# A change to a kernel

A Trainium2 kernel in Tile. Each change is traced through the code before it is run; then its result is given, and at the end why.

## The inputs

From the reference program:

~~~python
kernel_name = 'mk_adaln_d2_jaxref_r4_15f364'
~~~

The reference program's inputs, by name, type and shape:

~~~text
L0_attn_x: float32 [2, 1024, 512]
L0_attn_Wk: float32 [64, 512]
L0_attn_Wv: float32 [64, 512]
L0_attn_Wq: float32 [64, 512]
L0_attn_Wa_w: float32 [64, 512]
L0_attn_Wa_b: float32 [64]
L0_attn_lam: float32 [64]
L0_attn_norm_w: float32 [64]
L0_attn_Wo: float32 [512, 64]
L0_ffn_w_gate_up: float32 [4096, 512]
L0_ffn_w_proj: float32 [512, 2048]
L0_c: float32 [2, 512]
L0_wmod: float32 [512, 3072]
L1_attn_time_decay: float32 [512]
L1_attn_time_first: float32 [512]
L1_attn_time_mix_key: float32 [1, 1, 512]
L1_attn_time_mix_value: float32 [1, 1, 512]
L1_attn_time_mix_receptance: float32 [1, 1, 512]
L1_attn_Wk: float32 [512, 512]
L1_attn_Wv: float32 [512, 512]
L1_attn_Wr: float32 [512, 512]
L1_attn_Wo: float32 [512, 512]
L1_ffn_wq_gate: int32 [1408, 512]
L1_ffn_s_gate: float32 [1408]
L1_ffn_wq_up: int32 [1408, 512]
L1_ffn_s_up: float32 [1408]
L1_ffn_wq_down: int32 [512, 1408]
L1_ffn_s_down: float32 [512]
L1_c: float32 [2, 512]
L1_wmod: float32 [512, 3072]
~~~

## The kernel

This version passes the check below. Parts that the changes do not touch are left out, as marked.

~~~python
from contextlib import ExitStack
import concourse.bass as bass
import concourse.tile as tile
from concourse import mybir
from concourse.masks import make_identity
from concourse._compat import with_exitstack
F32 = mybir.dt.float32
BF16 = mybir.dt.bfloat16
F32R = mybir.dt.float32r
I32 = mybir.dt.int32
AF = mybir.ActivationFunctionType
ALU = mybir.AluOpType
PSUM = bass.MemoryType.PSUM
P = 128
B, S, D = 2, 1024, 512
ND = D // P
TT = 64
NC = S // TT
GT = 2
NG = NC // GT
TG = GT * TT
NTOK = GT * P
GF = 4
NTF = GF * P
LAG = 2
DS = 64
LEVELS = (1, 2, 4, 8, 16, 32)
H0 = 2048
NH0 = H0 // P
H1 = 1408
NH1 = H1 // P
DH = D // 2
MC = 64
LN_EPS = 1e-5
F32_EPS = 1.1920928955078125e-07
@with_exitstack
def block_pair_kernel(ctx: ExitStack, tc: tile.TileContext, a: dict, out: bass.AP):
    nc = tc.nc
    def pool(stack, name, bufs=1, **kw):
        return stack.enter_context(tc.tile_pool(name=name, bufs=bufs, **kw))
# ... lines 41 to 43 left out
    wts = pool(ctx, "wts")
    w0 = pool(ctx, "w0")
    qp = pool(ctx, "qp", bufs=2)
    def ct(shape, name, dt=F32, p=None):
        return (p or const).tile(shape, dt, tag=name, name=name)
# ... lines 49 to 72 left out
    for key, val in (("ln", LN_EPS), ("rms_y", 1e-6), ("rms_h", F32_EPS)):
# ... lines 74 to 77 left out
    def load_x(c0, c1):
        for b in range(B):
            nc.sync.dma_start(
                xs[b * TT:(b + 1) * TT, c0:c1, :],
                a["x"][b, c0 * TT:c1 * TT, :].rearrange("(c t) n -> t c n", t=TT),
            )
    def small_vec(src, name, cols):
        t = ct([P, cols], name)
        nc.sync.dma_start(t, src.rearrange("(c p) -> p c", p=P))
        return t
    def twice(src, name):
        t = ct([P, 1], name)
        for b in range(B):
            nc.sync.dma_start(t[b * DS:(b + 1) * DS, :], src.unsqueeze(1))
        return t
    def cond(layer):
        cT = ct([P, ND, B], f"cT{layer}")
        nc.sync.dma_start(cT, a[f"c{layer}"].rearrange("(k p) b -> p k b", p=P))
        sc = ct([P, ND, B], f"sc{layer}")
        nc.scalar.activation(sc, cT, AF.Sigmoid)
        scp = ct([P, ND, MC], f"scp{layer}")
        nc.vector.memset(scp, 0.0)
        nc.vector.tensor_mul(scp[:, :, 0:B], sc, cT)
        return scp
    def load_wmod(wmp, layer, i, eng):
        halves = []
        for s in range(2):
            wm = wmp.tile([P, ND, DH], F32, tag="wm", name=f"wm{layer}_{i}_{s}", bufs=3)
            c0 = i * D + s * DH
            eng.dma_start(
                wm, a[f"wmod{layer}"][:, c0:c0 + DH].rearrange("(k p) n -> p k n", p=P)
            )
            halves.append(wm)
        return halves
    def mod_rows(wm, psp, tag, scp, name, tmp):
        ps = psp.tile([P, D], F32, tag=tag, name=f"ps_{name}")
        for s in range(2):
            for k in range(ND):
                r = k % 2 * MC
                nc.tensor.matmul(
                    ps[r:r + MC, s * DH:(s + 1) * DH], scp[:, k, :], wm[s][:, k, :],
                    start=(k < 2), stop=(k >= 2),
                )
        rows = tmp.tile([P, D], F32, tag="mrow", name=f"mrow_{name}")
        nc.scalar.copy(rows, ps)
        return rows
    def mod_cols(rows, psp, tag, name, plus_one):
        ps = psp.tile([P, ND, B], F32, tag=tag, name=f"pc_{name}")
        for d in range(ND):
            nc.tensor.matmul(
                ps[:, d, :], rows[:, d * P:(d + 1) * P], pick[:, 0:P:TT], start=True, stop=True
            )
        t = ct([P, ND * B], name)
        nc.vector.tensor_scalar_add(t, ps.rearrange("p d b -> p (d b)"), 1.0 if plus_one else 0.0)
        return t
    def mod_gate(rows, psp, tag, name, p):
        ps = psp.tile([P, D], F32, tag=tag, name=f"pg_{name}")
        nc.tensor.matmul(ps, pick, rows, start=True, stop=True)
        g = ct([P, D], name, p=p)
        mag = work.tile([P, D], F32, tag="mag", name=f"mag_{name}")
        nc.scalar.activation(mag, ps, AF.Abs)
        nc.vector.tensor_scalar_max(mag, mag, 0.25)
        nc.vector.tensor_scalar(g, ps, 0.0, 2.0, ALU.is_ge, ALU.mult)
        nc.vector.scalar_tensor_tensor(g, g, 1.0, mag, ALU.subtract, ALU.mult)
        return g
    def norm_tokens(g, tile_of, name):
        mv = small.tile([P, GF, 2], F32, tag="mvf", name=f"mv_{name}")
        for j in range(GF):
            st = small.tile([P, 6], F32, tag="st", name=f"st_{name}_{j}")
# ... lines 147 to 149 left out
        xns = []
# ... lines 151 to 156 left out
        return xns
    def modulated(xns, pt_of, ht_of, layer, parts, name):
        for d in range(ND):
            pt = pt_of([P, GF, B, TT], f"pt_{name}_{d}")
            for j in range(GF):
                nc.tensor.transpose(
                    pt[:, j].rearrange("p b t -> p (b t)"), xns[j][:, d * P:(d + 1) * P], ident
                )
            if len(parts) == 1:
                htv = parts[0][:, d]
                ht = htv.rearrange("p (j b t) -> p j b t", j=GF, b=B)
            else:
                ht = ht_of([P, GF, B, TT], f"ht_{name}_{d}")
                htv = ht.rearrange("p j b t -> p (j b t)")
            for b in range(B):
                k = d * B + b
                nc.scalar.activation(
                    ht[:, :, b], pt[:, :, b], AF.Identity,
                    scale=mods[f"cb{layer}"][:, k:k + 1], bias=mods[f"sb{layer}"][:, k:k + 1],
                )
            if len(parts) == 2:
                hh, hl = parts
                nc.scalar.copy(hh[:, d], htv)
                eng = nc.vector if d % 2 else nc.gpsimd
                eng.tensor_tensor(hl[:, d], htv, hh[:, d].bitcast(F32), ALU.subtract)
    def residual(c, po, rs, gate, name):
        t = work.tile([P, D], F32, tag="res", name=f"res_{name}_{c}")
        if rs is None:
            nc.vector.tensor_tensor(t, po, gate, ALU.mult)
        else:
            nc.vector.scalar_tensor_tensor(t, po, rs, gate, ALU.mult, ALU.mult)
        nc.gpsimd.tensor_tensor(x[c], x[c], t, ALU.add)
    def rsqrt(src, count, key, n, name):
        r = small.tile([P, n], F32, tag=f"irms_{key}", name=f"rs_{name}")
        nc.vector.tensor_scalar(r, src, 1.0 / count, eps[key], ALU.mult, ALU.add)
        nc.gpsimd.tensor_tensor(r, r, mhalf.to_broadcast([P, n]), ALU.pow)
        return r
    mods = {}
    with ExitStack() as la:
        wgu = [
            wts.tile([P, ND, 2, 4 * P], F32R, tag=f"wa{s}", name=f"wgu{s}") for s in range(4)
# ... lines 198 to 235 left out
        def both(to, weights, moving, start=True, stop=True, **kw):
            for b in range(B):
                rows = slice(b * DS, (b + 1) * DS)
                nc.tensor.matmul(
                    to[rows], weights[rows], moving[rows], start=start, stop=stop, **kw
                )
        def project(g):
            mv = small.tile([P, GT, 2], F32, tag="mv", name=f"mv_a_{g}")
            for j in range(GT):
                st = small.tile([P, 6], F32, tag="st", name=f"st_a_{g}_{j}")
# ... lines 246 to 248 left out
            off = small.tile([P, GT], F32, tag="off", name=f"off_a_{g}")
            nc.vector.scalar_tensor_tensor(off, mv[:, :, 0], -1.0, rstd, ALU.mult, ALU.mult)
            xns = []
            for j in range(GT):
                xn = work.tile([P, D], F32, tag="xn", name=f"xn_a_{g}_{j}", bufs=2)
# ... lines 254 to 257 left out
            hT = proj.tile([P, ND, GT, B, TT], F32, tag="hT", name=f"hTa_{g}")
            for d0 in range(0, ND, 2):
                pt = ps_p.tile([P, 2, GT, B, TT], F32, tag="pp", name=f"pt_a_{g}_{d0}")
# ... lines 261 to 273 left out
            pk = ps_p.tile([P, 3, TG], F32, tag="pp", name=f"pk_{g}")
# ... lines 275 to 282 left out
            sq = proj.tile([P, 2, TG], F32, tag="kqsq", name=f"kqsq_{g}")
            nc.scalar.activation(sq, pk[:, 0:2, :], AF.Square)
            al = proj.tile([P, TG], F32, tag="al", name=f"al_{g}", bufs=2)
            nc.scalar.activation(al, pk[:, 2, :], AF.Tanh, scale=0.5, bias=wab)
            nc.scalar.activation(al, al, AF.Exp, scale=clog, bias=clog)
            pv = ps_p.tile([P, GT, DS], F32, tag="pp", name=f"pv_{g}")
# ... lines 289 to 294 left out
            v = scan.tile([P, GT, DS], F32, tag="v", name=f"v_{g}")
            nc.scalar.copy(v, pv)
            pn = ps_p.tile([P, 2, B], F32, tag="pp", name=f"pn_{g}")
            for i in range(2):
                nc.tensor.matmul(pn[:, i, :], sq[:, i, :], bcols, start=True, stop=True)
            rt = small.tile([P, 2 * B], F32, tag="rt", name=f"rt_{g}")
            nc.vector.tensor_scalar_max(rt, pn.rearrange("p i b -> p (i b)"), 1e-24)
            nc.gpsimd.tensor_tensor(rt, rt, mhalf.to_broadcast([P, 2 * B]), ALU.pow)
            rb = proj.tile([P, 2 * B, DS], F32, tag="rb", name=f"rb_{g}")
            nc.scalar.copy(rb, rt.unsqueeze(2).to_broadcast([P, 2 * B, DS]))
            pr = ps_p.tile([P, 2, TG], F32, tag="pp", name=f"pr_{g}")
# ... lines 306 to 310 left out
            rn = proj.tile([P, 2, TG], F32, tag="rn", name=f"rn_{g}")
            nc.scalar.copy(rn, pr)
            kqr = proj.tile([P, 3, TG], F32, tag="kqr", name=f"kqr_{g}", bufs=2)
# ... lines 314 to 316 left out
        def pairs(g, kqr, al, v):
# ... lines 318 to 320 left out
            kl = pair.tile([P, GT, TT], F32, tag="kl", name=f"kl_{g}", bufs=2)
# ... lines 322 to 325 left out
            pd = ps_g.tile([P, GT, TT], F32, tag="pg", name=f"pd_{g}")
# ... lines 327 to 332 left out
            for h in LEVELS:
                nb = TT // (2 * h)
                ps = ps_g.tile([P, GT, 3, TT // 2], F32, tag="pg", name=f"pg_{g}_{h}")
# ... lines 336 to 358 left out
                nxt = pair.tile([P, GT * nb], F32, tag=f"tot{h}", name=f"tot_{g}_{h}")
                nc.vector.tensor_tensor(nxt, tv[:, :, 0], tv[:, :, 1], ALU.mult)
                tot = nxt
            atot = scan.tile([P, GT], F32, tag="atot", name=f"atot_{g}")
            nc.vector.tensor_copy(atot, tot)
            pe = ps_g.tile([P, GT, 2, TT], F32, tag="pg", name=f"pe_{g}")
# ... lines 365 to 367 left out
            kem = scan.tile([P, GT, 2, TT], F32, tag="kem", name=f"kem_{g}")
            nc.scalar.copy(kem, pe)
            im = pair.tile([P, GT, TT], F32, tag="im", name=f"im_{g}")
# ... lines 371 to 373 left out
            pm2 = ps_g.tile([P, GT, TT], F32, tag="pg", name=f"pm2_{g}")
            for j in range(GT):
                both(pm2[:, j], gmv[:, j, 0], kem[:, j, 1])
            m2 = pair.tile([P, GT, TT], F32, tag="m2", name=f"m2_{g}")
            nc.scalar.copy(m2, pm2)
            pse = ps_g.tile([P, GT, TT], F32, tag="pg", name=f"pse_{g}")
            for j in range(GT):
                both(pse[:, j], m2[:, j], im[:, j])
            inv = scan.tile([P, GT, TT], F32, tag="inv", name=f"inv_{g}")
# ... lines 383 to 385 left out
        def surprise(pe, name):
            t = "_t" if name[-1] == "t" else ""
            sq = step.tile([P, DS], F32, tag=f"sq{t}", name=f"sq_{name}")
            err = step.tile([P, 1], F32, tag=f"err{t}", name=f"err_{name}")
            th = step.tile([P, 1], F32, tag=f"th{t}", name=f"th_{name}")
            nc.scalar.activation(sq, pe, AF.Square, accum_out=err)
            nc.scalar.activation(th, err, AF.Tanh, scale=0.5 / (1.0 + 1e-6))
            return th
        def twice_residual(pu, th, w, name):
            z = "_t" if name[-1] == "t" else ""
            t = step.tile([P, DS], F32, tag=f"rt{z}", name=f"rt_{name}")
            nc.vector.scalar_tensor_tensor(t, w, -2.0, pu, ALU.mult, ALU.add)
            r = step.tile([P, DS], F32, tag=f"r{z}", name=f"r_{name}")
            nc.vector.scalar_tensor_tensor(r, pu, th, t, ALU.mult, ALU.add)
            return r
        def chunk_in(j, ops, name):
            gbv, kqd, kem, inv, atot, v = ops
            h = state[0]
            be = ps_u.tile([P, 2, DS], F32, tag="u", name=f"u_{name}")
            nc.tensor.matmul(
                be, ident, v[:, j].unsqueeze(1).to_broadcast([P, 2, DS]), start=True, stop=True
            )
            for i in range(2):
                both(be[:, i], kqd[:, i, j], h, start=False, skip_group_check=True)
            return be[:, 0], be[:, 1]
        def chunk_out(j, ops, w, yT, ysq, name):
            gbv, kqd, kem, inv, atot, v = ops
            h = state[0]
            ph = ps_c.tile([P, DS], F32, tag="c", name=f"ph_{name}")
            both(ph, kem[:, j, 0], w)
            hn = step.tile([P, DS], F32, tag="h", name=f"h_{name}")
            nc.vector.scalar_tensor_tensor(hn, h, atot[:, j:j + 1], ph, ALU.mult, ALU.add)
            state[0] = hn
            py = ps_o.tile([P, TT], F32, tag="o", name=f"py_{name}")
# ... lines 420 to 425 left out
        def delta_chunk(c, j, ops, yT, ysq):
            gbv, kqd, kem, inv, atot, v = ops
            pu, pe = chunk_in(j, ops, f"{c}")
            b0 = step.tile([P, DS], F32, tag="b0", name=f"b0_{c}")
            nc.vector.tensor_copy(b0, pu)
            pw = ps_c.tile([P, DS], F32, tag="c", name=f"pw_{c}")
            both(pw, inv[:, j], b0)
            wa = step.tile([P, DS], F32, tag="wa", name=f"wa_{c}")
# ... lines 434 to 437 left out
            pd = ps_c.tile([P, DS], F32, tag="c", name=f"pd_{c}")
            both(pd, inv[:, j], r)
            w = step.tile([P, DS], F32, tag="w", name=f"w_{c}")
            nc.vector.scalar_tensor_tensor(w, pd, 0.5, wa, ALU.mult, ALU.add)
            dw = step.tile([P, DS], F32, tag="dw", name=f"dw_{c}")
# ... lines 443 to 447 left out
            for t, to in ((r, miss), (w, size)):
                sq = step.tile([P, DS], F32, tag="sq_t", name=f"sq_{c}_{to.name}")
                nc.scalar.activation(sq, t, AF.Square, accum_out=to[:, c:c + 1])
        def general_chunk(c, j, ops, yT, ysq, gp):
            gbv, kqd, kem, inv, atot, v = ops
            pu, pe = chunk_in(j, ops, f"{c}_g")
            be0 = gp.tile([P, 2, DS], F32, tag="b0", name=f"b0_{c}_g")
            w = gp.tile([P, DS], F32, tag="w", name=f"w_{c}_g")
# ... lines 456 to 458 left out
            with tc.For_i(0, TT):
                be = ps_u.tile([P, 2, DS], F32, tag="u", name=f"u_{c}_s")
# ... lines 461 to 465 left out
                pd = ps_c.tile([P, DS], F32, tag="c", name=f"pd_{c}_s")
# ... lines 467 to 469 left out
        def attention_out(g, yT, ysq, name):
            pss = ps_o.tile([P, GT], F32, tag="o", name=f"pssy_{name}")
            for j in range(GT):
                both(pss[:, j:j + 1], ysq[:, j], ones)
            r = rsqrt(pss, DS, "rms_y", GT, f"y_{name}")
            for j in range(GT):
                po = ps_o.tile([P, D], F32, tag="o", name=f"poa_{name}_{j}")
                both(po, yT[:, j], wo)
                residual(GT * g + j, po, r[:, j:j + 1], mods["ga0"], "a")
        def scan_all(chunk, p, name):
            h = p.tile([P, DS], F32, tag="h", name=f"h_init{name}")
            nc.vector.memset(h, 0.0)
            state[0] = h
            for g in range(NG):
# ... lines 484 to 486 left out
                yT = scan.tile([P, GT, TT], F32, tag="yT", name=f"yT_{g}{name}")
                ysq = scan.tile([P, GT, TT], F32, tag="ysq", name=f"ysq_{g}{name}")
# ... lines 489 to 494 left out
        for key, i, eng in (("sa0", 0, nc.sync), ("ca0", 1, nc.scalar)):
# ... lines 496 to 502 left out
        nc.scalar.activation(clog, clog, AF.Exp, scale=-1.0)
# ... lines 504 to 514 left out
        def ternary(dst, src, psp, tag, name):
            def qt(tag):
                return qp.tile([P, 512], BF16, tag=tag, name=f"{tag}_{name}")
            st = qp.tile([P, 512], F32, tag="qst", name=f"qst_{name}")
# ... lines 519 to 523 left out
            pm = psp.tile([P, 512], F32, tag=tag, name=f"pm_{name}")
# ... lines 525 to 536 left out
        later = [(0, n) for n in ("ga0", "sb0", "cb0", "gb0")]
# ... lines 538 to 552 left out
        def quantize(n):
            for d, s in blocks[:n]:
                ternary(
                    wgu[s % 4][:, d, s // 4, :],
                    a["wgu"][d * P:(d + 1) * P, s * 512:(s + 1) * 512], ps_q, "q", f"gu{d}_{s}",
                )
            del blocks[:n]
# ... lines 560 to 562 left out
        held = ct([P, 1], "held", p=w0a)
        nc.vector.tensor_reduce(held, miss, mybir.AxisListType.X, ALU.add)
        pf = ps_q.tile([1, 1], F32, tag="q", name="pf")
        nc.tensor.matmul(pf, held, ones, start=True, stop=True)
# ... lines 567 to 580 left out
        wpp = pool(ctx, "wpp")
        wp = [wpp.tile([P, 4, D], F32R, tag=f"wp{s}", name=f"wp{s}") for s in range(4)]
        misc = pool(ctx, "ps_mm", bufs=4, space=PSUM)
        ps_o = pool(la, "ps_o", bufs=1, space=PSUM)
        ffn = work = pool(la, "ffn", bufs=2)
        def ffn_norm(g):
            return norm_tokens(g, lambda j: ffn.tile(
                [P, D], F32, tag="xnf", name=f"xn_f_{g}_{j}", bufs=GF
            ), f"f_{g}")
        def ffn_parts(g, xns):
            hh = ffn.tile([P, ND, NTF], F32R, tag="hh", name=f"hh_{g}", bufs=1)
            hl = ffn.tile([P, ND, NTF], F32R, tag="hl", name=f"hl_{g}", bufs=1)
            modulated(
                xns, lambda shape, n: misc.tile(shape, F32, tag="gu", name=n),
                lambda shape, n: ffn.tile(shape, F32, tag="ht", name=n), "0", (hh, hl), f"f_{g}",
            )
            return hh, hl
        def ternary_ffn(g, parts, between):
            acc = ffn.tile([P, NTF], F32, tag="acc", name=f"acc_{g}", bufs=1)
            pos = [
                ps_o.tile([P, D], F32, tag=f"po{j}", name=f"pof_{g}_{j}") for j in range(GF)
            ]
            def project_out(i, *hs):
                for z, part in enumerate(hs):
                    for j in range(GF):
                        nc.tensor.matmul(
                            pos[j], part[:, j * P:(j + 1) * P], wp[i // 4][:, i % 4, :],
                            start=(i == 0 and z == 0), stop=(i == NH0 - 1 and z == 1),
                        )
            hs = []
            for i in range(NH0):
                if g == 0:
                    ternary(
                        wp[i // 4][:, i % 4, :], a["wp"][i * P:(i + 1) * P, :], misc, "gu", f"p{i}"
                    )
                gu = []
                for s in range(2):
                    o = misc.tile([P, NTF], F32, tag="gu", name=f"gu_{g}_{i}_{s}")
                    n = 0
                    for d in range(ND):
                        for part in parts:
                            nc.tensor.matmul(
                                o, wgu[i // 4][:, d, s, (i % 4) * P:(i % 4 + 1) * P],
                                part[:, d],
                                start=(n == 0), stop=(n == 2 * ND - 1),
                            )
                            n += 1
                    gu.append(o)
                sg = ffn.tile([P, NTF], F32, tag="sg", name=f"sg_{g}_{i}")
                nc.scalar.activation(sg, gu[0], AF.Sigmoid)
                nc.vector.tensor_tensor(sg, gu[0], sg, ALU.mult)
                h = sg
                nc.vector.tensor_tensor(h, gu[1], sg, ALU.mult)
                h1 = ffn.tile([P, NTF], F32R, tag="h0h", name=f"h0h_{g}_{i}", bufs=LAG + 1)
                nc.scalar.copy(h1, h)
                h2 = ffn.tile([P, NTF], F32R, tag="h0l", name=f"h0l_{g}_{i}", bufs=LAG + 1)
                nc.gpsimd.tensor_tensor(h2, h, h1.bitcast(F32), ALU.subtract)
                if i == 0:
                    nc.scalar.activation(acc, h, AF.Square)
                else:
                    hq = ffn.tile([P, NTF], F32, tag="hq", name=f"hq_{g}_{i}", bufs=1)
                    nc.scalar.activation(hq, h, AF.Square)
                    nc.gpsimd.tensor_tensor(acc, acc, hq, ALU.add)
                hs.append((h1, h2))
                if i >= LAG:
                    project_out(i - LAG, *hs[i - LAG])
                between(i)
            for i in range(NH0 - LAG, NH0):
                project_out(i, *hs[i])
            pss = misc.tile([P, GF], F32, tag="gu", name=f"pssf_{g}")
            for j in range(GF):
                nc.tensor.matmul(
                    pss[:, j:j + 1], acc[:, j * P:(j + 1) * P], ones, start=True, stop=True
                )
            r = rsqrt(pss, H0, "rms_h", GF, f"h_{g}")
            for j in range(GF):
                residual(GF * g + j, pos[j], r[:, j:j + 1], mods["gb0"], "f")
        parts = ffn_parts(0, ffn_norm(0))
        for g in range(NC // GF):
            later = []
            def between(i):
                if g + 1 < NC // GF:
                    if i == NH0 - 4:
                        later.append(ffn_norm(g + 1))
                    if i == NH0 - 1:
                        later.append(ffn_parts(g + 1, later.pop()))
            ternary_ffn(g, parts, between)
            parts = later[0] if later else None
    HS = 4
    NS = -(-NH1 // HS)
    nsq = NS * ND * 2 + NH1
    isize = ct([P, nsq], "isize")
    nc.vector.memset(isize, 0.0)
    zp = ct([P, 1], "zp")
    nc.vector.memset(zp, -128.0)
    zero = ct([P, 1], "zero")
    nc.vector.memset(zero, 0.0)
    def set_width(s):
        return min(HS, NH1 - s * HS)
    def gate_up(s, dt=F32R, name=""):
        return wts.tile([P, ND, 2, HS * P], dt, tag=f"wa{s}", name=f"wi{s}{name}")
    def down(s, dt=F32R, name=""):
        n = set_width(s)
        if s == NS - 1:
            return ffn.tile([P, n, D], dt, tag="wd", name=f"wdi{s}{name}", bufs=1)
        return wpp.tile([P, n, D], dt, tag=f"wp{s * 3}", name=f"wdi{s}{name}")
    def to_float(t, src, stage, col, junk, name):
        n = t.shape[-1]
        st = stage()[:, 0:n]
        nc.sync.dma_start(st, src)
        nc.scalar.activation(t, st, AF.Identity, bias=zp)
        if junk is not None:
            nc.scalar.activation(
                junk[:, 0:n], t.bitcast(F32), AF.Square, accum_out=isize[:, col:col + 1]
            )
    def convert_gate_up(s, t, stage, junk=None):
        n = set_width(s) * P
        for d in range(ND):
            for z, key in enumerate(("wq_gate", "wq_up")):
                to_float(
                    t[:, d, z, 0:n], a[key][d * P:(d + 1) * P, s * HS * P:s * HS * P + n],
                    stage, (s * ND + d) * 2 + z, junk, f"g{s}_{d}_{z}",
                )
    def convert_down(i, wdi, stage, junk=None):
        to_float(
            wdi[i // HS][:, i % HS], a["wq_down"][i * P:(i + 1) * P, :], stage,
            NS * ND * 2 + i, junk, f"d{i}",
        )
    def int_parts(g, xns, split, name, pt_of, ht_of):
        if split and g % 2:
            hp = wts.tile([P, 2, ND, NTF], F32R, tag="wa3", name=f"hp_{g}{name}")
            hps = [hp[:, z] for z in range(2)]
        else:
            hps = [
                wpp.tile(
                    [P, ND, NTF], F32R if split else F32, tag=f"wp{1 + z}", name=f"hp_{g}_{z}{name}"
                ) for z in range(1 + split)
            ]
        modulated(xns, pt_of, ht_of, "1", hps, f"i_{g}{name}")
        return hps
    wgi, wkvr = [], []
    for s, key in enumerate(("wk1", "wv1", "wr1", "wo1")):
        if s < NS:
            wgi.append(gate_up(s))
        t = wpp.tile([P, ND, D], F32, tag=f"wp{s}", name=f"w1_{key}")
        nc.sync.dma_start(t, a[key].rearrange("(k p) n -> p k n", p=P))
        wkvr.append(t)
    wo1 = wkvr.pop()
    HB = 2 * B
    with ExitStack() as lr:
        pw = pool(lr, "ps_pw", bufs=2, space=PSUM)
        at = pool(lr, "at", bufs=1)
        work = at
        tmix = ct([P, 3, ND], "tmix", p=at)
        for i, n in enumerate(("mk", "mv", "mr")):
            nc.sync.dma_start(tmix[:, i, :], a[n].rearrange("(c p) -> p c", p=P))
        pos = ct([P, ND], "wpos", p=at)
        nc.sync.dma_start(pos, a["td"].rearrange("(c p) -> p c", p=P))
        nc.scalar.activation(pos, pos, AF.Exp)
        decay = ct([P, ND], "decay", p=at)
        nc.vector.tensor_scalar_mul(decay, pos, -1.0)
        first = ct([P, ND], "first", p=at)
        nc.sync.dma_start(first, a["tf"].rearrange("(c p) -> p c", p=P))
        nfirst = ct([P, ND], "nfirst", p=at)
        nc.vector.tensor_scalar_mul(nfirst, first, -1.0)
        dec = ct([P, ND, B, TG + 1], "dec", p=at)
        nc.vector.tensor_copy(
            dec, decay.unsqueeze(2).unsqueeze(3).to_broadcast([P, ND, B, TG + 1])
        )
        nc.vector.memset(dec[:, :, :, 0:1], -2e38)
        s1z = [ct([P, HB, TG + 1], f"s1_{z}", p=at) for z in range(2)]
        for z in range(2):
            nc.gpsimd.memset(s1z[z][:, :, 0:1], 0.0)
        kvt = wts.tile([P, 4 * HS * P * 2], F32, tag="wa3", name="kvt")
        nk, nv = HB * (TG + 1), HB * TG
        keys, vals, recs = [], [], []
        for z in range(2):
            o = z * (nk + 2 * nv)
            keys.append(kvt[:, o:o + nk].rearrange("p (r t) -> p r t", r=HB))
            vals.append(kvt[:, o + nk:o + nk + nv].rearrange("p (r t) -> p r t", r=HB))
            recs.append(
                kvt[:, o + nk + nv:o + nk + 2 * nv].rearrange("p (r t) -> p r t", r=HB)
            )
            nc.gpsimd.memset(keys[z][:, :, 0:1], -1e38)
        stage = kvt[:, 2 * (nk + 2 * nv):2 * (nk + 2 * nv) + HS * P].bitcast(I32)
        hlast = [None]
        mlast, ndlast = [None, None], [None, None]
        def front(g):
            mv = small.tile([P, GT, 2], F32, tag="mv", name=f"mv_w_{g}")
            for j in range(GT):
                st = small.tile([P, 6], F32, tag="st", name=f"st_w_{g}_{j}")
                nc.vector.bn_stats(st, x[GT * g + j])
                nc.vector.bn_aggr(mv[:, j, :], st)
            rstd = rsqrt(mv[:, :, 1], 1.0, "ln", GT, f"w_{g}")
            off = small.tile([P, GT], F32, tag="off", name=f"off_w_{g}")
            nc.vector.scalar_tensor_tensor(off, mv[:, :, 0], -1.0, rstd, ALU.mult, ALU.mult)
            xns = []
            for j in range(GT):
                xn = qp.tile([P, D], F32, tag="qst", name=f"xn_w_{g}_{j}")
                nc.scalar.activation(
                    xn, x[GT * g + j], AF.Identity, scale=rstd[:, j:j + 1], bias=off[:, j:j + 1]
                )
                xns.append(xn)
            hT = at.tile([P, ND * B, TG + 1], F32, tag="hT", name=f"hT_w_{g}", bufs=2)
            if g == 0:
                nc.vector.memset(hT[:, :, 0:1], 0.0)
            else:
                nc.gpsimd.tensor_copy(hT[:, :, 0:1], hlast[0][:, :, TG:TG + 1])
            hlast[0] = hT
            for d0 in range(0, ND, 2):
                pt = misc.tile([P, 2, GT, B, TT], F32, tag="gu", name=f"pt_w_{g}_{d0}")
                for e in range(2):
# ... lines 793 to 798 left out
                    for b in range(B):
                        k = d * B + b
                        nc.scalar.activation(
                            hT[:, k, 1:TG + 1].rearrange("p (j t) -> p j t", j=GT), pt[:, e, :, b],
                            AF.Identity,
                            scale=mods["ca1"][:, k:k + 1], bias=mods["sa1"][:, k:k + 1],
                        )
            diff = at.tile([P, ND * B, TG], F32, tag="diff", name=f"diff_{g}")
            nc.vector.tensor_tensor(diff, hT[:, :, 1:TG + 1], hT[:, :, 0:TG], ALU.subtract)
            for i in range(3):
                xm = []
                for d, tag in enumerate(("q_ab", "q_sg", "q_sc", "q_m")):
                    t = qp.tile([P, B, TG], F32, tag=tag, name=f"xm_{g}_{i}_{d}")
# ... lines 812 to 817 left out
                for z in range(2):
                    ps = misc.tile([P, HB, TG], F32, tag="gu", name=f"pkvr_{g}_{i}_{z}")
# ... lines 820 to 827 left out
                    if i == 0:
                        if g:
                            nc.gpsimd.tensor_copy(
                                keys[z][:, :, 0:1], mlast[z][:, :, TG:TG + 1]
                            )
                        nc.scalar.copy(keys[z][:, :, 1:TG + 1], ps)
                    elif i == 1:
                        nc.scalar.copy(vals[z], ps)
                    else:
                        nc.scalar.activation(recs[z], ps, AF.Exp, scale=-1.0)
        def flat(t):
            return t.rearrange("p r t -> p (r t)")
        def recurrence(g, z, rw):
            k, v, ez = keys[z], vals[z], recs[z]
            name = f"{g}_{z}"
            m = at.tile([P, HB, TG + 1], F32, tag="m", name=f"m_{name}", bufs=2)
            nc.vector.tensor_tensor_scan(
                flat(m), dec[:, 2 * z:2 * z + 2].rearrange("p c b t -> p (c b t)"), flat(k),
                zero, ALU.add, ALU.max,
            )
            dd = at.tile([P, HB, TG], F32, tag="dd", name=f"dd_{name}", bufs=2)
            nc.vector.tensor_tensor(dd, m[:, :, 0:TG], k[:, :, 1:TG + 1], ALU.subtract)
            mlast[z] = m
            s1 = s1z[z]
            sv = at.tile([P, 2, HB, TG + 1], F32, tag="sv", name=f"sv_{name}")
            ee = at.tile([P, 2, HB, TG], F32, tag="ee", name=f"ee_{name}")
            s2 = sv[:, 1, :, 1:TG + 1]
            if g:
                nc.gpsimd.tensor_copy(sv[:, :, :, 0:1], ndlast[z][:, :, :, TG:TG + 1])
            else:
                nc.gpsimd.memset(sv[:, :, :, 0:1], 0.0)
            for to, sign, bias in (
                (s2, 1.0, decay), (s1[:, :, 1:TG + 1], -1.0, pos),
                (ee[:, 1], 1.0, nfirst), (dd, -1.0, first),
            ):
                for c in range(2):
                    rows = slice(c * B, (c + 1) * B)
                    nc.scalar.activation(
                        to[:, rows], dd[:, rows], AF.Relu, scale=sign,
                        bias=bias[:, 2 * z + c:2 * z + c + 1],
                    )
                nc.scalar.activation(to, to, AF.Exp, scale=-1.0)
            nc.vector.tensor_tensor(sv[:, 0, :, 1:TG + 1], s2, v, ALU.mult)
            nd = at.tile([P, 2, HB, TG + 1], F32, tag="nd", name=f"nd_{name}", bufs=2)
            for n in range(2):
                nc.vector.tensor_tensor_scan(
                    flat(nd[:, n]), flat(s1), flat(sv[:, n]), zero, ALU.mult, ALU.add
                )
            ndlast[z] = nd
            nc.vector.tensor_tensor(ee[:, 0], ee[:, 1], v, ALU.mult)
            o = nd[:, :, :, 0:TG]
            nc.vector.tensor_tensor(
                o, o, dd.unsqueeze(1).to_broadcast([P, 2, HB, TG]), ALU.mult
            )
            nc.vector.tensor_tensor(o, o, ee, ALU.add)
            num, den = o[:, 0], o[:, 1]
            nc.vector.scalar_tensor_tensor(den, ez, 1.0, den, ALU.add, ALU.mult)
            nc.vector.reciprocal(den, den)
            nc.vector.tensor_tensor(
                rw[:, 2 * z:2 * z + 2].rearrange("p c b t -> p (c b) t"), num, den, ALU.mult
            )
        def rwkv_out(g, rw):
            for j in range(GT):
                po = pw.tile([P, D], F32, tag="pw", name=f"pow_{g}_{j}")
                for c in range(ND):
                    for b in range(B):
                        nc.tensor.matmul(
                            po[b * TT:(b + 1) * TT], rw[:, c, b, j * TT:(j + 1) * TT],
                            wo1[:, c, :], start=(c == 0), stop=(c == ND - 1),
                        )
                residual(GT * g + j, po, None, mods["ga1"], "w")
        front(0)
        hsg = ct([P, NH1], "hsgate")
        nc.sync.dma_start(hsg, a["s_gate"].rearrange("(c p) -> p c", p=P))
        nc.vector.tensor_scalar_mul(hsg, hsg, 0.5)
        sprod = ct([P, NH1], "sprod")
        nc.sync.dma_start(sprod, a["s_up"].rearrange("(c p) -> p c", p=P))
        nc.vector.tensor_mul(sprod, sprod, hsg)
        gb1 = mods["gb1"]
        sdn = w0.tile([P, D], F32, tag="gb0", name="sdn")
        nc.sync.dma_start(sdn, a["s_down"].unsqueeze(0).to_broadcast([P, D]))
        nc.vector.tensor_mul(gb1, gb1, sdn)
        for g in range(NG):
            rw = at.tile([P, ND, B, TG], F32, tag="rw", name=f"rw_{g}")
            for z in range(2):
                recurrence(g, z, rw)
            if g + 1 < NG:
                front(g + 1)
            rwkv_out(g, rw)
            if g < NS:
                junk = at.tile([P, HS * P], F32, tag="junk", name=f"junk_{g}")
                convert_gate_up(g, wgi[g], lambda: stage, junk)
        xn2 = [
            at.tile([P, 2, D], F32, tag="hT", name=f"xn_i_{j}", bufs=2) for j in range(2)
        ]
        parts = int_parts(
            0, norm_tokens(0, lambda j: xn2[j // 2][:, j % 2], "i_0"), True, "",
            lambda shape, n: misc.tile(shape, F32, tag="gu", name=n),
            lambda shape, n: qp.tile(shape, F32, tag="qst", name=n),
        )
        wdi = [down(0)]
        for i in range(HS):
            junk = at.tile([P, HS * P], F32, tag="junk", name=f"junk_d{i}")
            convert_down(
                i, wdi, (lambda: stage) if i % 2 else
                (lambda: w0.tile([P, D], I32, tag="gb0", name="ist_d")), junk
            )
    lf = ExitStack()
    ps_o = pool(lf, "ps_o1", bufs=1, space=PSUM)
    ffn = pool(lf, "ffn1", bufs=2)
    def int_stage():
        return ffn.tile([P, D], I32, tag="ist", name="ist", bufs=3)
    def gu_tile(shape, n):
        return misc.tile(shape, F32, tag="gu", name=n)
    def ht_tile(shape, n):
        return ffn.tile(shape, F32, tag="ht", name=n)
    def int_norm(g, name):
        return norm_tokens(g, lambda j: ffn.tile(
            [P, D], F32, tag="xnf", name=f"xn_i_{g}_{j}{name}", bufs=GF
        ), f"i_{g}{name}")
    def int_out(g, pos, name):
        for j in range(GF):
            c = GF * g + j
            o = ffn.tile([P, D], F32, tag="oi", name=f"oi_{c}{name}", bufs=GF)
# ... lines 952 to 960 left out
    def int_ffn(g, parts, wgi, wdi, between, name):
        pos = [
            ps_o.tile([P, D], F32, tag=f"po{j}", name=f"poi_{g}_{j}{name}") for j in range(GF)
        ]
        last_part = len(parts) - 1
        def project_out(i, *hs):
            for z, part in enumerate(hs):
                for j in range(GF):
                    nc.tensor.matmul(
                        pos[j], part[:, j * P:(j + 1) * P], wdi[i // HS][:, i % HS, :],
                        start=(i == 0 and z == 0), stop=(i == NH1 - 1 and z == last_part),
                    )
        def project_last(i, *hs):
            for j in range(GF):
                for z, part in enumerate(hs):
                    nc.tensor.matmul(
                        pos[j], part[:, j * P:(j + 1) * P], wdi[i // HS][:, i % HS, :],
                        start=False, stop=(z == last_part),
                    )
        hs = []
        for i in range(NH1):
            gu = []
            for s in range(2):
                o = misc.tile([P, NTF], F32, tag="gu", name=f"gui_{g}_{i}_{s}{name}")
# ... lines 985 to 991 left out
            th = ffn.tile([P, NTF], F32, tag="th", name=f"th_{g}_{i}{name}", bufs=LAG + 2)
# ... lines 993 to 996 left out
            if last_part:
                h1 = ffn.tile([P, NTF], F32R, tag="h0h", name=f"h1h_{g}_{i}", bufs=LAG + 1)
                nc.scalar.copy(h1, h)
                h2 = ffn.tile([P, NTF], F32R, tag="h0l", name=f"h1l_{g}_{i}", bufs=LAG + 1)
# ... lines 1001 to 1011 left out
    NF = NC // GF
    wdi += [down(s) for s in range(1, NS)]
    for g in range(NF):
        later = []
        def between(i):
            if g == 0 and i + HS < NH1:
                junk = ffn.tile([P, D], F32, tag="ist", name=f"junk_e{i}", bufs=3)
                convert_down(i + HS, wdi, int_stage, junk)
            if g + 1 < NF:
                if i == NH1 - 5:
                    later.append(int_norm(g + 1, ""))
                if i == NH1 - 3:
                    later.append(int_parts(
                        g + 1, later.pop(), True, "", gu_tile, ht_tile
                    ))
        int_ffn(g, parts, wgi, wdi, between, "")
        parts = later[0] if later else None
# ... lines 1029 to 1031 left out
    pf = misc.tile([1, 1], F32, tag="gu", name="pfi")
# ... lines 1033 to 1051 left out
_SRC = {
# ... lines 1053 to 1069 left out
def kernel(**inputs):
# ... lines 1071 to 1075 left out
    for short, (name, transposed) in _SRC.items():
# ... lines 1077 to 1083 left out
        args[short] = nc.dram_tensor(
            f"in_{short}", v.shape, mybir.dt.from_np(v.dtype), kind="ExternalInput"
        ).ap()
    out = nc.dram_tensor("out_0", (B, S, D), F32, kind="ExternalOutput").ap()
# ... lines 1088 to 1092 left out
~~~

## The check

Each version is built for the chip and then run in the instruction-level simulator with its race detector on. The run must end, and the outputs must be finite and agree with the reference within bounds. A version can fail by a data race, a semaphore race, a deadlock, NaN or inf, wrong values, a read of memory that it has not written, or a refusal by the build. The simulator fills memory that was never written with NaN and refuses most reads of bytes that still belong to an earlier tile. Tile gives a tile its slot at its first write; tiles of one tag take their slots in the order in which the code first writes them, while other ready work may be reordered; a deadlock over slots is found when the kernel is built.

## Change 1, to the kernel above

~~~diff
--- before.py
+++ after.py
@@ -655,102 +655,70 @@
             r = rsqrt(pss, H0, "rms_h", GF, f"h_{g}")
             for j in range(GF):
                 residual(GF * g + j, pos[j], r[:, j:j + 1], mods["gb0"], "f")
-        parts = ffn_parts(0, ffn_norm(0))
-        for g in range(NC // GF):
-            later = []
-            def between(i):
-                if g + 1 < NC // GF:
-                    if i == NH0 - 4:
-                        later.append(ffn_norm(g + 1))
-                    if i == NH0 - 1:
-                        later.append(ffn_parts(g + 1, later.pop()))
-            ternary_ffn(g, parts, between)
-            parts = later[0] if later else None
-    HS = 4
-    NS = -(-NH1 // HS)
-    nsq = NS * ND * 2 + NH1
-    isize = ct([P, nsq], "isize")
-    nc.vector.memset(isize, 0.0)
-    zp = ct([P, 1], "zp")
-    nc.vector.memset(zp, -128.0)
-    zero = ct([P, 1], "zero")
-    nc.vector.memset(zero, 0.0)
-    def set_width(s):
-        return min(HS, NH1 - s * HS)
-    def gate_up(s, dt=F32R, name=""):
-        return wts.tile([P, ND, 2, HS * P], dt, tag=f"wa{s}", name=f"wi{s}{name}")
-    def down(s, dt=F32R, name=""):
-        n = set_width(s)
-        if s == NS - 1:
-            return ffn.tile([P, n, D], dt, tag="wd", name=f"wdi{s}{name}", bufs=1)
-        return wpp.tile([P, n, D], dt, tag=f"wp{s * 3}", name=f"wdi{s}{name}")
-    def to_float(t, src, stage, col, junk, name):
-        n = t.shape[-1]
-        st = stage()[:, 0:n]
-        nc.sync.dma_start(st, src)
-        nc.scalar.activation(t, st, AF.Identity, bias=zp)
-        if junk is not None:
-            nc.scalar.activation(
-                junk[:, 0:n], t.bitcast(F32), AF.Square, accum_out=isize[:, col:col + 1]
-            )
-    def convert_gate_up(s, t, stage, junk=None):
-        n = set_width(s) * P
-        for d in range(ND):
-            for z, key in enumerate(("wq_gate", "wq_up")):
-                to_float(
-                    t[:, d, z, 0:n], a[key][d * P:(d + 1) * P, s * HS * P:s * HS * P + n],
-                    stage, (s * ND + d) * 2 + z, junk, f"g{s}_{d}_{z}",
-                )
-    def convert_down(i, wdi, stage, junk=None):
-        to_float(
-            wdi[i // HS][:, i % HS], a["wq_down"][i * P:(i + 1) * P, :], stage,
-            NS * ND * 2 + i, junk, f"d{i}",
-        )
-    def int_parts(g, xns, split, name, pt_of, ht_of):
-        if split and g % 2:
-            hp = wts.tile([P, 2, ND, NTF], F32R, tag="wa3", name=f"hp_{g}{name}")
-            hps = [hp[:, z] for z in range(2)]
-        else:
-            hps = [
-                wpp.tile(
-                    [P, ND, NTF], F32R if split else F32, tag=f"wp{1 + z}", name=f"hp_{g}_{z}{name}"
-                ) for z in range(1 + split)
-            ]
-        modulated(xns, pt_of, ht_of, "1", hps, f"i_{g}{name}")
-        return hps
-    wgi, wkvr = [], []
-    for s, key in enumerate(("wk1", "wv1", "wr1", "wo1")):
-        if s < NS:
-            wgi.append(gate_up(s))
-        t = wpp.tile([P, ND, D], F32, tag=f"wp{s}", name=f"w1_{key}")
-        nc.sync.dma_start(t, a[key].rearrange("(k p) n -> p k n", p=P))
-        wkvr.append(t)
-    wo1 = wkvr.pop()
-    HB = 2 * B
-    with ExitStack() as lr:
-        pw = pool(lr, "ps_pw", bufs=2, space=PSUM)
-        at = pool(lr, "at", bufs=1)
-        work = at
-        tmix = ct([P, 3, ND], "tmix", p=at)
+        HS = 4
+        NS = -(-NH1 // HS)
+        nsq = NS * ND * 2 + NH1
+        isize = ct([P, nsq], "isize")
+        nc.vector.memset(isize, 0.0)
+        zp = ct([P, 1], "zp")
+        nc.vector.memset(zp, -128.0)
+        zero = ct([P, 1], "zero")
+        nc.vector.memset(zero, 0.0)
+        def set_width(s):
+            return min(HS, NH1 - s * HS)
+        def gate_up(s, dt=F32R, name=""):
+            return wts.tile([P, ND, 2, HS * P], dt, tag=f"wa{s}", name=f"wi{s}{name}")
+        def down(s, dt=F32R, name=""):
+            n = set_width(s)
+            if s == NS - 1:
+                return ffn.tile([P, n, D], dt, tag="wd", name=f"wdi{s}{name}", bufs=1)
+            return wpp.tile([P, n, D], dt, tag=f"wp{s * 3}", name=f"wdi{s}{name}")
+        def to_float(t, src, stage, col, junk, name):
+            n = t.shape[-1]
+            st = stage()[:, 0:n]
+            nc.sync.dma_start(st, src)
+            nc.scalar.activation(t, st, AF.Identity, bias=zp)
+            if junk is not None:
+                nc.scalar.activation(
+                    junk[:, 0:n], t.bitcast(F32), AF.Square, accum_out=isize[:, col:col + 1]
+                )
+        def convert_gate_up(s, t, stage, junk=None):
+            n = set_width(s) * P
+            for d in range(ND):
+                for z, key in enumerate(("wq_gate", "wq_up")):
+                    to_float(
+                        t[:, d, z, 0:n], a[key][d * P:(d + 1) * P, s * HS * P:s * HS * P + n],
+                        stage, (s * ND + d) * 2 + z, junk, f"g{s}_{d}_{z}",
+                    )
+        def convert_down(i, wdi, stage, junk=None):
+            to_float(
+                wdi[i // HS][:, i % HS], a["wq_down"][i * P:(i + 1) * P, :], stage,
+                NS * ND * 2 + i, junk, f"d{i}",
+            )
+        def int_parts(g, xns, split, name, pt_of, ht_of):
+            if split and g % 2:
+                hp = wts.tile([P, 2, ND, NTF], F32R, tag="wa3", name=f"hp_{g}{name}")
+                hps = [hp[:, z] for z in range(2)]
+            else:
+                hps = [
+                    wpp.tile(
+                        [P, ND, NTF], F32R if split else F32, tag=f"wp{1 + z}", name=f"hp_{g}_{z}{name}"
+                    ) for z in range(1 + split)
+                ]
+            modulated(xns, pt_of, ht_of, "1", hps, f"i_{g}{name}")
+            return hps
+        wgi, wkvr = [], []
+        for s, key in enumerate(("wk1", "wv1", "wr1", "wo1")):
+            if s < NS:
+                wgi.append(gate_up(s))
+            t = wpp.tile([P, ND, D], F32, tag=f"wp{s}", name=f"w1_{key}")
+            nc.sync.dma_start(t, a[key].rearrange("(k p) n -> p k n", p=P))
+            wkvr.append(t)
+        wo1 = wkvr.pop()
+        HB = 2 * B
+        tmix = ct([P, 3, ND], "tmix")
         for i, n in enumerate(("mk", "mv", "mr")):
             nc.sync.dma_start(tmix[:, i, :], a[n].rearrange("(c p) -> p c", p=P))
-        pos = ct([P, ND], "wpos", p=at)
-        nc.sync.dma_start(pos, a["td"].rearrange("(c p) -> p c", p=P))
-        nc.scalar.activation(pos, pos, AF.Exp)
-        decay = ct([P, ND], "decay", p=at)
-        nc.vector.tensor_scalar_mul(decay, pos, -1.0)
-        first = ct([P, ND], "first", p=at)
-        nc.sync.dma_start(first, a["tf"].rearrange("(c p) -> p c", p=P))
-        nfirst = ct([P, ND], "nfirst", p=at)
-        nc.vector.tensor_scalar_mul(nfirst, first, -1.0)
-        dec = ct([P, ND, B, TG + 1], "dec", p=at)
-        nc.vector.tensor_copy(
-            dec, decay.unsqueeze(2).unsqueeze(3).to_broadcast([P, ND, B, TG + 1])
-        )
-        nc.vector.memset(dec[:, :, :, 0:1], -2e38)
-        s1z = [ct([P, HB, TG + 1], f"s1_{z}", p=at) for z in range(2)]
-        for z in range(2):
-            nc.gpsimd.memset(s1z[z][:, :, 0:1], 0.0)
         kvt = wts.tile([P, 4 * HS * P * 2], F32, tag="wa3", name="kvt")
         nk, nv = HB * (TG + 1), HB * TG
         keys, vals, recs = [], [], []
@@ -765,6 +733,7 @@
         stage = kvt[:, 2 * (nk + 2 * nv):2 * (nk + 2 * nv) + HS * P].bitcast(I32)
         hlast = [None]
         mlast, ndlast = [None, None], [None, None]
+        home = []
         def front(g):
             mv = small.tile([P, GT, 2], F32, tag="mv", name=f"mv_w_{g}")
             for j in range(GT):
@@ -781,12 +750,12 @@
                     xn, x[GT * g + j], AF.Identity, scale=rstd[:, j:j + 1], bias=off[:, j:j + 1]
                 )
                 xns.append(xn)
-            hT = at.tile([P, ND * B, TG + 1], F32, tag="hT", name=f"hT_w_{g}", bufs=2)
+            hp, tag, bufs = home or (at, "hT", 2)
+            hT = hp.tile([P, ND * B, TG + 1], F32, tag=tag, name=f"hT_w_{g}", bufs=bufs)
             if g == 0:
                 nc.vector.memset(hT[:, :, 0:1], 0.0)
             else:
-                nc.gpsimd.tensor_copy(hT[:, :, 0:1], hlast[0][:, :, TG:TG + 1])
-            hlast[0] = hT
+                nc.gpsimd.tensor_copy(hT[:, :, 0:1], hlast[0])
             for d0 in range(0, ND, 2):
                 pt = misc.tile([P, 2, GT, B, TT], F32, tag="gu", name=f"pt_w_{g}_{d0}")
                 for e in range(2):
@@ -803,7 +772,13 @@
                             AF.Identity,
                             scale=mods["ca1"][:, k:k + 1], bias=mods["sa1"][:, k:k + 1],
                         )
-            diff = at.tile([P, ND * B, TG], F32, tag="diff", name=f"diff_{g}")
+            if g == 0:
+                hlast[0] = ct([P, ND * B, 1], "hcol")
+                nc.gpsimd.tensor_copy(hlast[0], hT[:, :, TG:TG + 1])
+            else:
+                hlast[0] = hT[:, :, TG:TG + 1]
+            tag = "hl" if home else "diff"
+            diff = hp.tile([P, ND * B, TG], F32, tag=tag, name=f"diff_{g}", bufs=1)
             nc.vector.tensor_tensor(diff, hT[:, :, 1:TG + 1], hT[:, :, 0:TG], ALU.subtract)
             for i in range(3):
                 xm = []
@@ -835,6 +810,44 @@
                         nc.scalar.copy(vals[z], ps)
                     else:
                         nc.scalar.activation(recs[z], ps, AF.Exp, scale=-1.0)
+        def front_early():
+            home[:] = (ffn, "hh", 1)
+            front(0)
+        parts = ffn_parts(0, ffn_norm(0))
+        for g in range(NC // GF):
+            later = []
+            def between(i):
+                if g + 1 < NC // GF:
+                    if i == NH0 - 4:
+                        later.append(ffn_norm(g + 1))
+                    if i == NH0 - 1:
+                        later.append(ffn_parts(g + 1, later.pop()))
+                elif i == NH0 - 1:
+                    front_early()
+            ternary_ffn(g, parts, between)
+            parts = later[0] if later else None
+    with ExitStack() as lr:
+        home[:] = ()
+        pw = pool(lr, "ps_pw", bufs=2, space=PSUM)
+        at = pool(lr, "at", bufs=1)
+        work = at
+        pos = ct([P, ND], "wpos", p=at)
+        nc.sync.dma_start(pos, a["td"].rearrange("(c p) -> p c", p=P))
+        nc.scalar.activation(pos, pos, AF.Exp)
+        decay = ct([P, ND], "decay", p=at)
+        nc.vector.tensor_scalar_mul(decay, pos, -1.0)
+        first = ct([P, ND], "first", p=at)
+        nc.sync.dma_start(first, a["tf"].rearrange("(c p) -> p c", p=P))
+        nfirst = ct([P, ND], "nfirst", p=at)
+        nc.vector.tensor_scalar_mul(nfirst, first, -1.0)
+        dec = ct([P, ND, B, TG + 1], "dec", p=at)
+        nc.vector.tensor_copy(
+            dec, decay.unsqueeze(2).unsqueeze(3).to_broadcast([P, ND, B, TG + 1])
+        )
+        nc.vector.memset(dec[:, :, :, 0:1], -2e38)
+        s1z = [ct([P, HB, TG + 1], f"s1_{z}", p=at) for z in range(2)]
+        for z in range(2):
+            nc.gpsimd.memset(s1z[z][:, :, 0:1], 0.0)
         def flat(t):
             return t.rearrange("p r t -> p (r t)")
         def recurrence(g, z, rw):
@@ -896,7 +909,6 @@
                             wo1[:, c, :], start=(c == 0), stop=(c == ND - 1),
                         )
                 residual(GT * g + j, po, None, mods["ga1"], "w")
-        front(0)
         hsg = ct([P, NH1], "hsgate")
         nc.sync.dma_start(hsg, a["s_gate"].rearrange("(c p) -> p c", p=P))
         nc.vector.tensor_scalar_mul(hsg, hsg, 0.5)
~~~

### Trace

1. The hunks in order.
 - The loop `for g in range(NC // GF)` and `parts = ffn_parts(0, ffn_norm(0))` move down, below `front`.
 - The block from `HS = 4` to `HB = 2 * B` moves up, into the scope of `la`. It touches `isize`, `zp`, `zero`, the helper functions, `wgi` (tags `wa0` to `wa2`) and the `w1_*` loads (tags `wp0` to `wp3`).
 - `tmix` moves from `at` to `const`. `wpos`, `decay`, `first`, `nfirst`, `dec` and `s1z` move down but stay in `at`.
 - `kvt` (tag `wa3`) and its two memsets now precede the FFN loop.
 - `front` takes its pool and tag from `home`: either `(ffn, "hh", 1)` or `(at, "hT", 2)`. `diff` uses tag `hl` or `diff`.
 - `hlast` becomes a column, `hcol` for g = 0 and a slice of `hT` later.
 - `front_early` runs at `i == NH0 - 1` of the last FFN group. The old `front(0)` call goes.

2. Names in the moved block. `front` mentions `at`, which is bound only under `lr`. The line `hp, tag, bufs = home or (at, "hT", 2)` short-circuits, since `home[:] = (ffn, "hh", 1)` is non-empty during the early call. Later `home[:] = ()` makes it fall back, and `at` is bound by the time any `front(g + 1)` runs. `ffn` is still the pool of `la` at the early call. The Python names hold.

3. Sizes in the borrowed slots. `hT` needs 8 × 129 × 4 = 4128 bytes per partition, and `hh` holds 4 × 512 × 4 = 8192. `diff` needs 8 × 128 × 4 = 4096 in `hl`, also 8192. Both fit. `hcol` adds 32 bytes and `tmix` 64 bytes (48, padded to a multiple of 32) to `const`; this growth is small.

4. `hcol`: is it written before its first read? At g = 0, `nc.gpsimd.tensor_copy(hlast[0], hT[:, :, TG:TG + 1])` stands after the activations that fill columns 1 to 128. At g = 1, `nc.gpsimd.tensor_copy(hT[:, :, 0:1], hlast[0])` reads it. At g ≥ 2 the slice belongs to the previous `hT`, and `bufs=2` lets old and new coexist. Tile tracks both dependencies, so this place is closed.

5. `kvt` in tag `wa3`. The old holder is `wgu[3]`, whose tile was filled by `quantize` through `wgu[s % 4]`. Some of those lines are left out, but the printed calls stand before the moved block. The new first write of `kvt` is `nc.gpsimd.memset(keys[z][:, :, 0:1], -1e38)`, placed before the FFN matmuls that read `wgu[i // 4]` for i = 12 to 15 in both groups. Does that make a cycle? The memset must wait for the last `wgu[3]` reader, at g = 1, i = 15. Those matmuls read `parts` and `wgu`, and nothing of `kvt`. Other ready work, such as the GpSimd subtraction for `h2`, may be scheduled past the waiting memset. `front_early` needs `kvt`, but it follows the i = 15 gate matmuls. On the stated slot rules this one resolves: late, with no circle.

6. `wgi` in `wa0` to `wa2`. NH1 = 1408 / 128 = 11, so NS = 3 and `gate_up(s)` is called for s = 0, 1, 2. Calling `tile()` takes no slot. Their first writes are in `convert_gate_up`, after the FFN loop in code, so the order against `wgu[0..2]` is kept.

7. The `w1_*` tiles in `wp0` to `wp3`. `pool(ctx, "wpp")` has `bufs=1`, one slot per tag. Two tiles compete first for each tag: `wp[s]`, made by `wp = [wpp.tile([P, 4, D], F32R, tag=f"wp{s}", ...)]`, and `w1_wk1`, `w1_wv1`, `w1_wr1`, `w1_wo1`. Which is first written first?
 - `wp[s]` gets its slot at its first write, not at that list. Its writes are in `ternary_ffn`, under `if g == 0:`, through `ternary(wp[i // 4][:, i % 4, :], a["wp"]..., misc, "gu", f"p{i}")`. For i = 0 this fills `wp[0]`, for i = 4 `wp[1]`, for i = 8 `wp[2]`, for i = 12 `wp[3]`.
 - All lines between the creation of `wp` and the moved block are printed. They define `ffn_norm`, `ffn_parts` and `ternary_ffn` and call none of them, so no write of `wp` precedes the block.
 - The moved block executes `t = wpp.tile([P, ND, D], F32, tag=f"wp{s}", ...)` and at once `nc.sync.dma_start(t, a[key].rearrange(...))`. Its source is a DRAM input and the slot is empty.
 Before the change the whole FFN loop, with the writes and reads of `wp`, stood above these loads, and the loads took the slots second. After it, `w1_wk1` is the first tile written under `wp0`, and likewise for the other three tags.

8. When does `w1_wk1` leave `wp0`? Its release follows its last reader. `wkvr` holds `wk1`, `wv1` and `wr1`, and `wo1` is the popped one. The matmul lines of `front` that read `wkvr` are left out, so the exact reads in `front` cannot be quoted. The printed code does decide `wo1`: `rwkv_out` has `nc.tensor.matmul(po[...], rw[:, c, b, ...], wo1[:, c, :], ...)`, run for g = 0 through NG - 1 = 7. So tag `wp3` settles the matter without unseen lines.

9. Following `wp3` by hand.
 - `w1_wo1` is loaded first and holds the only slot of `wp3`.
 - In FFN group 0 at i = 12, `ternary` must write `wp[3]`; it waits for the release of `w1_wo1`.
 - That release waits for `rwkv_out(7)`, which reads `rw_7`, written by `recurrence(7, z, rw)` from `keys`, `vals` and `recs`.
 - `front(7)` normalises `x[14]` and `x[15]`, as `nc.vector.bn_stats(st, x[GT * g + j])` shows. Those tiles were last updated by `residual(GF * g + j, pos[j], ...)` in FFN group 3.
 - Even `front(0)` reads `x[0]`, which group 0 updates from `pos[0]`. `pos[0]` is complete only after `project_out(15, ...)`, whose matmul reads `wp[15 // 4]` = `wp[3]`.
 So `wp[3]` waits on `w1_wo1`, `w1_wo1` waits on the RWKV output, and that waits on `x` from an FFN that needs `wp[3]`. The circle is complete.

10. Can reordering break it? Tiles of one tag are first written in the order in which the code writes them, so `wp[3]` cannot be moved ahead of `w1_wo1`. Reordering other ready work leaves the four edges in place. No second slot exists, because the pool has `bufs=1` and neither `tile()` call gives `bufs`.

11. The remaining place is PSUM tag `gu`, with `bufs=4`, shared by the FFN, `front` and `pssf`. `front_early` stands before the last two `project_out` calls and `pss`, and its tiles are drained by ScalarE into `hT`, `keys`, `vals` and `recs`. No further circle shows here, though part of `front` is left out.

12. Weighing. The borrowed `hh` and `hl` slots, `hcol` and `kvt` close. The early loads into `wp0` to `wp3` do not: at least `wp3` gives a slot circle on every schedule, found when the kernel is built, before any value is computed. The forecast is a deadlock.

Verdict before the run: it deadlocks (chance of passing: 4 in 100).

### Result

The version deadlocked.

~~~text
DeadlockException: Deadlock detected!
Tile sdn_9602 (needed by I-9603, InstDMACopy from kernel.py::920) is waiting for a slot of tag 'gb0' of pool 'w0' (bufs=1); all of that tag's slots are held by gb0_957.
Tile kvt_6417 (needed by I-6418, InstMemset from kernel.py::732) is waiting for a slot of tag 'wa3' of pool 'wts' (bufs=1); all of that tag's slots are held by wgu3_101.
Tile wp0_6383 (needed by I-6509, InstTensorTensor from kernel.py::536) is waiting for a slot of tag 'wp0' (without tag= or offset=, a tile's tag is its name) of pool 'wpp' (bufs=1); all of that tag's slots are held by w1_wk1_6403.
Tile q_ab_p4_6699 (needed by I-6700, InstActivation from kernel.py::521) is waiting for a slot of tag 'q_ab' of pool 'qp' (bufs=2); all of that tag's slots are held by q_ab_p2_6587, q_ab_p3_6643.
Tile q_sg_p4_6701 (needed by I-6702, InstActivation from kernel.py::523) is waiting for a slot of tag 'q_sg' of pool 'qp' (bufs=2); all of that tag's slots are held by q_sg_p2_6589, q_sg_p3_6645.
Tile qst_p6_6809 (needed by I-6810, InstDMACopy from kernel.py::519) is waiting for a slot of tag 'qst' of pool 'qp' (bufs=2); all of that tag's slots are held by qst_p4_6697, qst_p5_6753.
Tile xn_f_2_0_7955 (needed by I-7956, InstTensorScalarPtr from kernel.py::153) is waiting for a slot of tag 'xnf' of pool 'ffn' (bufs=4); all of that tag's slots are held by xn_f_1_0_7217, xn_f_1_1_7219, xn_f_1_2_7221, xn_f_1_3_7223.
Tile q_m_p2_6596 (needed by I-6597, InstTensorScalarPtr from kernel.py::530) is waiting for a slot of tag 'q_m' of pool 'qp' (bufs=2); all of that tag's slots are held by q_m_p0_6502, q_m_p1_6548.
Tile q_d_p2_6599 (needed by I-6600, InstTensorTensor from kernel.py::533) is waiting for a slot of tag 'q_d' of pool 'qp' (bufs=2); all of that tag's slots are held by q_d_p0_6505, q_d_p1_6551.
[cut]
~~~

## Trying a fix

Steps 7 to 9 found it: `wp0_6383` (line 536) waits for `wp0`, held by `w1_wk1_6403`. The loads go behind each tag's FFN readers: three in `front_early`, `wo1` after the loop. The memset of `kvt_6417` also precedes `wgu3_101`'s readers. The message is cut.

~~~diff
--- before.py
+++ after.py
@@ -708,12 +708,9 @@
             modulated(xns, pt_of, ht_of, "1", hps, f"i_{g}{name}")
             return hps
-        wgi, wkvr = [], []
-        for s, key in enumerate(("wk1", "wv1", "wr1", "wo1")):
-            if s < NS:
-                wgi.append(gate_up(s))
+        wgi, wkvr = [gate_up(s) for s in range(NS)], []
+        def load_w1(s, key):
             t = wpp.tile([P, ND, D], F32, tag=f"wp{s}", name=f"w1_{key}")
             nc.sync.dma_start(t, a[key].rearrange("(k p) n -> p k n", p=P))
-            wkvr.append(t)
-        wo1 = wkvr.pop()
+            return t
         HB = 2 * B
         tmix = ct([P, 3, ND], "tmix")
@@ -730,5 +727,4 @@
                 kvt[:, o + nk + nv:o + nk + 2 * nv].rearrange("p (r t) -> p r t", r=HB)
             )
-            nc.gpsimd.memset(keys[z][:, :, 0:1], -1e38)
         stage = kvt[:, 2 * (nk + 2 * nv):2 * (nk + 2 * nv) + HS * P].bitcast(I32)
         hlast = [None]
@@ -812,4 +808,8 @@
                         nc.scalar.activation(recs[z], ps, AF.Exp, scale=-1.0)
         def front_early():
+            for s, key in enumerate(("wk1", "wv1", "wr1")):
+                wkvr.append(load_w1(s, key))
+            for z in range(2):
+                nc.gpsimd.memset(keys[z][:, :, 0:1], -1e38)
             home[:] = (ffn, "hh", 1)
             front(0)
@@ -829,4 +829,5 @@
     with ExitStack() as lr:
         home[:] = ()
+        wo1 = load_w1(3, "wo1")
         pw = pool(lr, "ps_pw", bufs=2, space=PSUM)
         at = pool(lr, "at", bufs=1)
~~~

At i = 15 of group 3, `project_out` has reached 13, so `wp0` to `wp2` have no later FFN reader, and all gate matmuls on `wgu[3]`, `hh` and `hl` stand earlier. `wo1` follows `project_out(15)`. Slot sizes stay the same. What remains is the unseen part of `front`, the four `gu` slots, and the lifetime of `hT` across the closing of `ffn`. These look sound, so a pass is likely. Chance of passing: 85 in 100.

The patched version passed the check.

The run confirms that the patched program builds and passes the check; it was not run on a chip. It does not separate the `w1_*` moves from the later memset of `kvt`, so whether that memset alone would lock is not proven. The patch cures the fault and keeps the early `front(0)`. Each `w1_*` load now stands in the code after the last FFN reader of its tag: `project_out(3)`, `project_out(7)` and `project_out(11)` of group 3 for `wp0` to `wp2`, and `project_out(15)` for `wp3`.

## Why change 1 failed

The rule that decides the case is given with the check: a tile takes its slot at its first write, and tiles of one tag are first written in code order. Before the change the whole FFN loop, with every write and read of `wp`, stood above the `w1_*` loads and above the memsets of `kvt`, so each load only waited for readers that came earlier in the code. After it, `w1_wk1_6403` held `wp0` when the FFN had to write `wp0_6383`. The lines of `front` that read `wk1` are left out, but `front` normalises an `x` that this same FFN has still to update.

On a chip. The build stops while the instructions are being ordered, so no program exists and nothing reaches a chip.

The trace in hindsight. Steps 7 to 10 decided it. Step 9 traced `wp3`, whose reader of `wo1` is printed, but "without unseen lines" in step 8 does not hold for the path that step 9 takes: the lines of `front` that carry `x` into `keys`, `vals` and `recs` are partly left out.

Step 5 is false in its count: "in both groups" and "at g = 1, i = 15". NC is 1024 // 64 = 16, so `NC // GF` is 4, and the last reader of `wgu[3]` is at g = 3, i = 15.

Step 5 also guessed that `h2` may pass the waiting memset. No run tested whether the early memset alone would lock; the patched version moves it into `front_early`, after those readers.

Step 8 rightly left the reads of `wkvr` open.

To carry over. When the first write of a tile is moved ahead of the first writes of other tiles of its tag, compare the first writes, not the tile() calls, of every tile of that tag. Where the tag then has no free slot for a later tile, check whether the last uses of the tiles that hold its slots depend on the work that needs the slot.
